# A change to a kernel

A Trainium2 kernel in raw Bass. Each change is traced through the code before it is run; then its result is given, and at the end why.

## The inputs

From the reference program:

~~~python
kernel_name = 'mk_adj_ffn_d1_adj_r2_6849b8'
~~~

The reference program's inputs, by name, type and shape:

~~~text
x: float32 [8, 1024, 128]
adj: int32 [1024, 1024]
L0_gnn_W: float32 [128, 128]
L0_gnn_a: float32 [256, 1]
L0_ffn_Wq_pk: float32 [128, 1024]
L0_ffn_pk_keys: float32 [2, 128, 8, 64]
L0_ffn_Wq: float32 [128, 1024]
L0_ffn_keys_table: float32 [131072, 128]
L0_ffn_values_table: float32 [131072, 128]
L0_ffn_Wo: float32 [1024, 128]
~~~

## The kernel

This version passes the check below. Parts that the changes do not touch are left out, as marked.

~~~python
from contextlib import ExitStack
import concourse.bass as bass
from concourse import mybir
ALU = mybir.AluOpType
ACT = mybir.ActivationFunctionType
F32 = mybir.dt.float32
BF16 = mybir.dt.bfloat16
I32 = mybir.dt.int32
U32 = mybir.dt.uint32
AX_X = mybir.AxisListType.X
P = 128
BATCH = 8
N = 1024
TILES = N // P
HEADS = 8
DK = 64
TOPK = 16
NUM_KV = P * P
KV = 2 * P
RING = 4
UNITS = TILES
PE_ROWS = 8
EPS = 1e-5
ALPHA = 0.2
BIG = 1e30
TAKEN = -3e38
STAIRS = [(0, 1, 16), (1, 1, 8), (2, 2, 5), (4, 4, 3), (8, 8, 1)]
CAND = sum(i * j for _, i, j in STAIRS)
def gat_and_product_key_attention(nc, x, adj, W, WT, a, WqpkT, keysT, Wq, table, Wo, out):
    with ExitStack() as ctx:
        def sb(name, shape, dt=F32):
            return ctx.enter_context(nc.sbuf_tensor(name, shape, dt))
        def bank(name, shape):
            return ctx.enter_context(nc.psum_tensor(name, shape, F32))
        def sem(name):
            return ctx.enter_context(nc.semaphore(name))
# ... lines 37 to 41 left out
        mask = sb("mask", [P, TILES, N])
        w_ext = sb("w_ext", [P, P + 1])
        w_t = sb("w_t", [P, P])
        a_sb = sb("a_sb", [P, 2])
        a_ext = sb("a_ext", [P, P + 1])
        w_dst = sb("w_dst", [P, P])
# ... lines 48 to 53 left out
        hnT = sb("hnT", [P, N])
        wh = sb("wh", [P, TILES, P + 1])
# ... lines 56 to 69 left out
        xt = sb("xt", [P, 2, P])
# ... lines 71 to 86 left out
        part = sb("part", [P, KV])
# ... lines 88 to 92 left out
        probT = sb("probT", [P, N])
        oT = sb("oT", [P, P])
        nmax = sb("nmax", [P, 1])
        psum_row = sb("psum_row", [P, 1])
        rz = sb("rz", [P, 1])
        R_MAX, R_M0, R_NM, R_SUM, R_RECIP, R_STD, R_RSTD = range(7)
        ps_sim = bank("ps_sim", [P, KV])
        ps_t = bank("ps_t", [P, 3, P])
        ps_w = bank("ps_w", [P, 4 * P])
        ps_s = bank("ps_s", [P, N])
        ps_p = bank("ps_p", [P, 2, 4 * P])
        ps_o = bank("ps_o", [P, 2, P])
        pw_ps = ps_w[:, 0:KV]
        wh_ps = ps_w[:, KV:KV + P + 1]
        oT_ps = ps_o[:, 0, :]
        y_ps = ps_o[:, 1, :]
        in_dma = sem("in_dma")
        adj_dma = sem("adj_dma")
        x_dma = sem("x_dma")
        out_dma = sem("out_dma")
        rows_dma = [sem(f"rows_dma{t}") for t in range(UNITS)]
        consts = sem("consts")
        dve_step = sem("dve_step")
        a_ready = sem("a_ready")
        masked = sem("masked")
        pk_mm = sem("pk_mm")
        pk_copied = sem("pk_copied")
        aux_mm = sem("aux_mm")
        aux_copied = sem("aux_copied")
# ... lines 122 to 125 left out
        hnT_copied = sem("hnT_copied")
        wh_mm = sem("wh_mm")
        wh_copied = sem("wh_copied")
# ... lines 129 to 135 left out
        g_neg = sem("g_neg")
# ... lines 137 to 143 left out
        sim_mm = sem("sim_mm")
# ... lines 145 to 151 left out
        rows_summed = sem("rows_summed")
# ... lines 153 to 169 left out
        HALVES = [1 + (t >= 4) for t in range(TILES)]
        HALVES_ALL = sum(HALVES)
        def halves(n, t):
            return n * HALVES_ALL + sum(HALVES[:t])
        wpk_t = ring[0:DK, 0, :, :].rearrange("p a b -> p (a b)")[:, 0:2 * HEADS * P] \
            .rearrange("p (m n) -> p m n", n=P)
        keys_t = ring[0:DK, 1, :, :].rearrange("p a b -> p (a b)")[:, 0:2 * HEADS * P] \
            .rearrange("p (m n) -> p m n", n=P)
        block = ctx.enter_context(nc.Block())
        @block.sync
        def _(sp):
            sp.dma_start(xin[:], x[0].rearrange("(t p) d -> p t d", p=P)).then_inc(x_dma, 16)
            sp.dma_start(w_ext[:, 0:P], W).then_inc(in_dma, 16)
            sp.dma_start(w_t[:], WT).then_inc(in_dma, 16)
            sp.dma_start(a_sb[:], a).then_inc(in_dma, 16)
            sp.dma_start(wpk_t, WqpkT).then_inc(in_dma, 16)
            sp.dma_start(keys_t, keysT).then_inc(in_dma, 16)
            sp.dma_start(wq[:], Wq.rearrange("p (h n) -> p h n", h=HEADS)).then_inc(in_dma, 16)
            sp.dma_start(wo[:], Wo.rearrange("(h p) n -> p h n", p=P)).then_inc(in_dma, 16)
            sp.dma_start(mask[:].bitcast(I32), adj.rearrange("(t p) n -> p t n", p=P)).then_inc(adj_dma, 16)
            def stores(b):
                for t in range(TILES):
                    sp.wait_ge(y_added, b * HEADS * UNITS + (HEADS - 1) * UNITS + t + 1)
                    sp.sem_inc(sp_mark, 1)
                    src = acc[:, bass.ds(b % 2, 1), t * P:(t + 1) * P].rearrange("p o n -> p (o n)")
                    dst_ = out[bass.ds(b, 1), t * P:(t + 1) * P, :].rearrange("o p n -> (o p) n")
                    sp.dma_start(dst_, src).then_inc(out_dma, 16)
            def load(b):
                sp.wait_ge(g_xn, b * TILES)
                sp.sem_inc(sp_mark, 1)
                sp.dma_start(xin[:], x[bass.ds(b, 1)].rearrange("o (t p) d -> (o p) t d", p=P)) \
                    .then_inc(x_dma, 16)
            load(1)
            with sp.Fori(2, BATCH) as b:
                load(b)
                stores(b - 2)
            stores(BATCH - 2)
            stores(BATCH - 1)
            sp.wait_ge(out_dma, BATCH * TILES * 16)
        @block.gpsimd
        def _(pool):
            nc.gpsimd.memset(ident[:], 0.0).then_inc(consts, 1)
            nc.gpsimd.memset(causal[:], 0.0).then_inc(consts, 1)
            nc.gpsimd.iota(rank_u[:], pattern=[[1, CAND], [0, TOPK]], base=0, channel_multiplier=0).then_inc(consts, 1)
            for h in range(HEADS):
                nc.gpsimd.memset(head_row[:, h:h + 1], float(h * NUM_KV)).then_inc(consts, 1)
            pool.wait_ge(consts, 3 + HEADS)
            nc.gpsimd.affine_select(out=ident[:], in_=ident[:], compare_op=ALU.not_equal, fill=1.0,
                                    base=0, pattern=[[-1, P]], channel_multiplier=1).then_inc(consts, 1)
            nc.gpsimd.affine_select(out=causal[:], in_=causal[:], compare_op=ALU.is_ge, fill=-BIG,
                                    base=0, pattern=[[-1, P]], channel_multiplier=1).then_inc(consts, 1)
            def gathers(t):
                for k in range(TOPK):
                    pool.indirect_dma_start(
                        out=ring[:, t % RING, k, :], out_offset=None, in_=table,
                        in_offset=bass.IndirectOffsetOnAxis(ap=idx[:, t, k:k + 1], axis=0),
                        bounds_check=HEADS * NUM_KV - 1, oob_is_err=True).then_inc(rows_dma[t], 16)
            for t in range(UNITS):
                pool.wait_ge(idx_ready, t + 1)
                if t == 0:
                    pool.wait_ge(pk_mm, 2)
                if t >= RING:
                    pool.wait_ge(rows_summed, t - RING + 1)
                gathers(t)
            with pool.Fori(1, BATCH * HEADS) as n:
                for t in range(UNITS):
                    pool.wait_ge(idx_ready, n * UNITS + t + 1)
                    pool.wait_ge(rows_summed, n * UNITS + t - RING + 1)
                    pool.sem_inc(pool_mark, 1)
                    gathers(t)
        @block.scalar
        def _(act):
            def projection(bn):
                act.wait_ge(hvar, bn + 1)
                nc.scalar.activation(rstd[:], mv[:, :, 1], ACT.Sqrt).then_inc(hstd, 1)
                for c in range(2):
                    act.wait_ge(hn_tp, 2 * bn + c + 1)
                    nc.scalar.copy(hnT[:, c * 512:(c + 1) * 512], ps_p[:, c, :]).then_inc(hnT_copied, 1)
                for t in range(TILES):
                    act.wait_ge(wh_mm, TILES * bn + t + 1)
                    nc.scalar.copy(wh[:, t, :], wh_ps).then_inc(wh_copied, 1)
                for c in range(2):
                    act.wait_ge(dst_mm, 2 * bn + c + 1)
                    nc.scalar.copy(dst[:, c * 512:(c + 1) * 512], ps_p[:, c, :]).then_inc(dst_copied, 1)
            def graph_exp(g):
                act.wait_ge(g_edge, g + 1)
                nc.scalar.activation(hn[:], edge[:], ACT.Exp, bias=row[:, R_NM:R_NM + 1],
                                     accum_out=row[:, R_SUM:R_SUM + 1]).then_inc(g_exp, 1)
            def graph_copy(g):
                for c in range(2):
                    act.wait_ge(g_tp, 2 * g + c + 1)
                    nc.scalar.copy(hnT[:, c * 512:(c + 1) * 512], ps_p[:, c, :]).then_inc(g_tp_copied, 1)
            def graph_elu(g):
                act.wait_ge(g_neg, g + 1)
                nc.scalar.activation(hneg[:], hneg[:], ACT.Exp).then_inc(g_elu, 1)
            def graph_sqrt(g):
                act.wait_ge(g_var, g + 1)
                nc.scalar.activation(row[:, R_STD:R_STD + 1], row[:, R_STD:R_STD + 1], ACT.Sqrt).then_inc(g_std, 1)
            def graph_keep(bn, it, g):
                act.wait_ge(g_xnT, g + 1)
                act.sem_inc(act_mark, 1)
                nc.scalar.copy(xnT[:, bass.ds(bn % 2, 1), bass.ds(it * P, P)].rearrange("p o n -> p (o n)"),
                               ps_t[:, 1, :]).then_inc(g_xnT_copied, 1)
            def choose_begin(b, a_unit, t):
                if not isinstance(a_unit, int) or a_unit >= 2:
                    act.wait_ge(q_mm, a_unit - 1)
                act.wait_ge(g_xnT_copied, b * TILES + t + 1)
                act.sem_inc(act_mark, 1)
                nc.scalar.copy(xt[:, t % 2, :],
                               xnT[:, bass.ds(b % 2, 1), t * P:(t + 1) * P].rearrange("p o n -> p (o n)")) \
                    .then_inc(xt_copied, 1)
            def choose_query(a_unit, t):
                act.wait_ge(q_mm, a_unit + 1)
                nc.scalar.mul(qT[:, t * P:(t + 1) * P], ps_t[:, 2, :], float(P) ** -0.5).then_inc(q_copied, 1)
            def choose_softmax(a_unit):
                act.wait_ge(top_ready, a_unit + 1)
                nc.scalar.activation(ew[:], top[:], ACT.Exp, bias=ntop[:, 0:1],
                                     accum_out=ewsum[:, 0:1]).then_inc(exp_top, 1)
            def query_weights(h, heads_done):
                act.wait_ge(q_mm, heads_done * UNITS)
                act.sem_inc(act_mark, 1)
                nc.scalar.copy(wq_cur[:], wq[:, bass.ds(h, 1), :].rearrange("p o n -> p (o n)")) \
                    .then_inc(wq_copied, 1)
            def diagonals(n, t):
                act.wait_ge(pw_mm, n * UNITS + t)
                act.wait_ge(idx_ready, n * UNITS + t + 1)
                for k in range(PE_ROWS):
                    nc.scalar.mul(diag[:, k, :], ident[:], wgt[:, t, k:k + 1]).then_inc(diag_ready, 1)
            def attend_begin(n, t):
                act.wait_ge(k_tp, n * UNITS + t + 1)
                nc.scalar.copy(kT[:, t * P:(t + 1) * P], ps_t[:, 0, :]).then_inc(k_copied, 1)
            def attend(n, t):
                cols = (t + 1) * P
                act.wait_ge(max_ready, n * UNITS + t + 1)
                nc.scalar.activation(prob[:, 0:cols], ps_s[:, 0:cols], ACT.Exp, bias=nmax[:, 0:1],
                                     accum_out=psum_row[:, 0:1]).then_inc(p_exp, 1)
                for c in range(HALVES[t]):
                    m = min(512, cols - 512 * c)
                    act.wait_ge(p_tp, halves(n, t) + c + 1)
                    nc.scalar.copy(probT[:, c * 512:c * 512 + m], ps_p[:, c, 0:m]).then_inc(p_copied, 1)
                act.wait_ge(o_mm, n * UNITS + t + 1)
                nc.scalar.copy(oT[:], oT_ps).then_inc(o_copied, 1)
            for g in range(4):
                act.wait_ge(pk_mm, g + 1)
                nc.scalar.copy(pk[:].rearrange("p h s n -> p (h s n)")[:, g * 512:(g + 1) * 512],
                               ps_p[:, g % 2, :]).then_inc(pk_copied, 1)
            act.wait_ge(aux_mm, 1)
            nc.scalar.copy(w_ext[:, P:P + 1], wh_ps[:, 0:1]).then_inc(aux_copied, 1)
            nc.scalar.copy(w_dst[:], wh_ps[:, 1:P + 1]).then_inc(aux_copied, 1)
            act.wait_ge(in_dma, 7 * 16)
            nc.scalar.copy(wq_cur[:], wq[:, 0, :]).then_inc(wq_copied, 1)
            projection(0)
            graph_exp(0)
            graph_copy(0)
            for it in range(TILES):
                graph_elu(it)
                if it < TILES - 1:
                    graph_exp(it + 1)
                graph_sqrt(it)
                graph_keep(0, it, it)
                if it < TILES - 1:
                    graph_copy(it + 1)
                choose_begin(0, it, it)
                choose_softmax(it)
                choose_query(it, it)
            choose_begin(0, UNITS, 0)
            diagonals(0, 0)
            query_weights(1, 1)
            def head(b, h, n, graph, ahead, first=False):
                if ahead and not first:
                    query_weights((h + 1) % HEADS, n + 1)
                for t in range(UNITS):
                    if graph:
                        g = n + TILES
                        if t == 1:
                            graph_exp(g)
                        if t == 2:
                            graph_copy(g)
                        if t == 4:
                            graph_elu(g)
                        if t == 5:
                            graph_sqrt(g)
                        if t == 6:
                            graph_keep(b + 1, h, g)
                    if t:
                        attend(n, t - 1)
                    elif not first:
                        attend(n - 1, UNITS - 1)
                    if t < UNITS - 1:
                        diagonals(n, t + 1)
                    elif ahead:
                        diagonals(n + 1, 0)
                    if ahead:
                        t1 = (t + 1) % UNITS
                        n1 = n + 1 + (t + 1) // UNITS
                        choose_begin(n1 // HEADS if graph else BATCH - 1, n1 * UNITS + t1, t1)
                        choose_softmax((n + 1) * UNITS + t)
                    attend_begin(n, t)
                    if ahead:
                        choose_query((n + 1) * UNITS + t, t)
                if not ahead:
                    attend(n, UNITS - 1)
# ... lines 372 to 380 left out
            with act.Fori(0, HEADS - 1) as h:
                head(last, h, last * HEADS + h, False, True)
            head(last, HEADS - 1, BATCH * HEADS - 1, False, False)
        @block.tensor
        def _(pe):
            def projection(bn):
                if not isinstance(bn, int):
                    pe.wait_ge(p_copied, halves((bn - 1) * HEADS, 0) - HALVES[-1])
                elif bn:
                    pe.wait_ge(g_tp_copied, 2 * TILES)
                else:
                    pe.wait_ge(pk_copied, 4)
                for c in range(2):
                    pe.wait_ge(hn_ready, TILES * bn + 4 * c + 4)
                    for j in range(4):
                        t = 4 * c + j
                        ins = nc.tensor.transpose(ps_p[:, c, j * P:(j + 1) * P], hn[:, t * P:(t + 1) * P], ident[:])
                    ins.then_inc(hn_tp, 1)
                for t in range(TILES):
                    pe.wait_ge(hnT_copied, 2 * bn + t // 4 + 1)
                    if t:
                        pe.wait_ge(wh_copied, TILES * bn + t)
                    else:
                        pe.wait_ge(g_neg, TILES * bn)
                        pe.wait_ge(aux_copied, 2)
                    nc.tensor.matmul(wh_ps, hnT[:, t * P:(t + 1) * P], w_ext[:], start=True, stop=True) \
                        .then_inc(wh_mm, 1)
                for c in range(2):
                    nc.tensor.matmul(ps_p[:, c, :], w_dst[:], hnT[:, c * 512:(c + 1) * 512],
                                     start=True, stop=True).then_inc(dst_mm, 1)
            def graph_transposes(g):
                pe.wait_ge(g_exp, g + 1)
                for c in range(2):
                    for j in range(4):
                        t = 4 * c + j
                        ins = nc.tensor.transpose(ps_p[:, c, j * P:(j + 1) * P], hn[:, t * P:(t + 1) * P], ident[:])
                    ins.then_inc(g_tp, 1)
            def graph_sum(bn, g):
                pe.wait_ge(wh_copied, TILES * (bn + 1))
                pe.wait_ge(g_neg, g)
                pe.wait_ge(g_tp_copied, 2 * g + 2)
                for j in range(TILES):
                    ins = nc.tensor.matmul(wh_ps[:, 0:P], hnT[:, j * P:(j + 1) * P], wh[:, j, 0:P],
                                           start=(j == 0), stop=(j == TILES - 1))
                ins.then_inc(g_mm, 1)
            def graph_turn(g, queries):
                pe.wait_ge(g_xn, g + 1)
                pe.wait_ge(g_xnT_copied, g)
                pe.wait_ge(q_copied, queries)
                nc.tensor.transpose(ps_t[:, 1, :], xn[:], ident[:]).then_inc(g_xnT, 1)
            def similarities(h, a_unit, t):
                pe.wait_ge(xt_copied, a_unit + 1)
                pe.wait_ge(sim_read, a_unit)
                nc.tensor.matmul(ps_sim[:], xt[:, t % 2, :],
                                 pk[:, bass.ds(h, 1), :, :].rearrange("p o s n -> p (o s n)"),
                                 start=True, stop=True).then_inc(sim_mm, 1)
            def query(a_unit, t):
                pe.wait_ge(q_copied, a_unit)
                pe.wait_ge(wq_copied, heads_made[0])
                nc.tensor.matmul(ps_t[:, 2, :], wq_cur[:], xt[:, t % 2, :], start=True, stop=True) \
                    .then_inc(q_mm, 1)
            heads_made = [1]
            def weigh(n, t, graph):
                u = n * UNITS + t
                pe.wait_ge(rows_dma[t], (n + 1) * TOPK * 16)
                pe.wait_ge(diag_ready, (u + 1) * PE_ROWS)
                pe.wait_ge(rows_summed, u)
                if t == 0:
                    pe.wait_ge(wh_copied, TILES * batch_made[0])
                if t == 4 and graph:
                    pe.wait_ge(g_neg, n + TILES + 1)
                for k in range(PE_ROWS):
                    ins = nc.tensor.matmul(pw_ps, diag[:, k, :], ring[:, t % RING, k, :],
                                           start=(k == 0), stop=(k == PE_ROWS - 1))
                ins.then_inc(pw_mm, 1)
            def scores(n, t):
                u = n * UNITS + t
                pe.wait_ge(rows_summed, u + 1)
                pe.wait_ge(q_copied, min((n + 1) * UNITS + t, BATCH * HEADS * UNITS) if isinstance(n, int)
                           else (n + 1) * UNITS + t)
                if t == 6:
                    pe.wait_ge(g_xnT_copied, graph_rows[0])
                nc.tensor.transpose(ps_t[:, 0, :], kv[:, t, 0:P], ident[:]).then_inc(k_tp, 1)
                pe.wait_ge(k_copied, u + 1)
                pe.wait_ge(p_exp, u)
# ... lines 466 to 473 left out
            batch_made = [1]
            def attend(h, n, t, graph):
                u = n * UNITS + t
                first_unit = isinstance(u, int) and u == 0
                pe.wait_ge(p_exp, u + 1)
                pe.wait_ge(p_copied, halves(n, t))
                if t == 1 and graph:
                    pe.wait_ge(g_tp_copied, graph_rows[0] * 2)
                if t == UNITS - 1 or first_unit:
                    pe.wait_ge(dst_copied, batch_made[0] * 2)
                for c in range(HALVES[t]):
                    for j in range(4 * c, min(4 * c + 4, t + 1)):
                        ins = nc.tensor.transpose(ps_p[:, c, (j % 4) * P:(j % 4 + 1) * P],
                                                  prob[:, j * P:(j + 1) * P], ident[:])
                    ins.then_inc(p_tp, 1)
                pe.wait_ge(y_added, u)
                pe.wait_ge(p_copied, halves(n, t) + HALVES[t])
                for j in range(t + 1):
                    ins = nc.tensor.matmul(oT_ps, kv[:, j, P:KV], probT[:, j * P:(j + 1) * P],
                                           start=(j == 0), stop=(j == t))
                ins.then_inc(o_mm, 1)
                pe.wait_ge(o_copied, u + 1)
                nc.tensor.matmul(y_ps, oT[:], wo[:, bass.ds(h, 1), :].rearrange("p o n -> p (o n)"),
                                 start=True, stop=True).then_inc(y_mm, 1)
            graph_rows = [None]
            pe.wait_ge(in_dma, 7 * 16)
            for g in range(4):
                if g >= 2:
                    pe.wait_ge(pk_copied, g - 1)
                for j in range(4):
                    m = 4 * g + j
                    ins = nc.tensor.matmul(ps_p[:, g % 2, j * P:(j + 1) * P], wpk_t[:, m, :], keys_t[:, m, :],
                                           start=True, stop=True)
                ins.then_inc(pk_mm, 1)
            pe.wait_ge(a_ready, 2)
            nc.tensor.matmul(wh_ps, w_t[:], a_ext[:], start=True, stop=True).then_inc(aux_mm, 1)
            pe.wait_ge(consts, 5 + HEADS)
            projection(0)
            pe.wait_ge(dst_copied, 2)
            graph_transposes(0)
            graph_sum(0, 0)
            for it in range(TILES):
                if it < TILES - 1:
                    pe.wait_ge(g_tp_copied, 2 * it + 2)
                    graph_transposes(it + 1)
                graph_turn(it, it)
                similarities(0, it, it)
                query(it, it)
                if it < TILES - 1:
                    graph_sum(0, it + 1)
            similarities(1, UNITS, 0)
            def head(b, h, n, graph, ahead, first=False):
                heads_made[0] = n + 2
                batch_made[0] = b + 2 if graph else BATCH
                graph_rows[0] = n + TILES + 1 if graph else BATCH * TILES
                for t in range(UNITS):
                    if graph and t == 3:
                        pe.wait_ge(rows_summed, n * UNITS + t)
                        graph_sum(b + 1, n + TILES)
                    weigh(n, t, graph)
                    if graph:
                        if t == 2:
                            pe.wait_ge(p_copied, halves(n, 1))
                            graph_transposes(n + TILES)
                        if t == 6:
                            graph_turn(n + TILES, (n + 1) * UNITS + t)
                    if t:
                        attend(h, n, t - 1, graph)
                    elif not first:
                        attend((h + HEADS - 1) % HEADS, n - 1, UNITS - 1, graph)
                    scores(n, t)
                    if ahead:
                        query((n + 1) * UNITS + t, t)
                        t1 = (t + 1) % UNITS
                        n1 = n + 1 + (t + 1) // UNITS
                        similarities(n1 % HEADS, n1 * UNITS + t1, t1)
                if not ahead:
                    attend(h, n, UNITS - 1, graph)
# ... lines 552 to 564 left out
        def _(dve):
            steps = [0]
            def step(ins):
                steps[0] += 1
                ins.then_inc(dve_step, 1)
                return steps[0]
            def after(count):
                dve.wait_ge(dve_step, count)
            def clear_steps():
                after(steps[0])
                dve.sem_clear(dve_step)
                steps[0] = 0
            def projection(bn):
                dve.wait_ge(x_dma, 16 * (bn + 1))
                for t in range(TILES):
                    c = step(nc.vector.bn_stats(stat[:, t, :], xin[:, t, :]))
                after(c)
                for t in range(TILES):
                    c = step(nc.vector.bn_aggr(mv[:, t, :], stat[:, t, :]))
                after(c)
                nc.vector.tensor_scalar(mv[:, :, 1], mv[:, :, 1], EPS, None, ALU.add).then_inc(hvar, 1)
                dve.wait_ge(hstd, bn + 1)
                c = step(nc.vector.reciprocal(rstd[:], rstd[:]))
                after(c)
                dve.wait_ge(g_mm, TILES * bn)
                for t in range(TILES):
                    nc.vector.tensor_scalar(hn[:, t * P:(t + 1) * P], xin[:, t, :], mv[:, t, 0:1],
                                            rstd[:, t:t + 1], ALU.subtract, ALU.mult).then_inc(hn_ready, 1)
            def graph_edges(bn, it, g):
                src = wh[:, bass.ds(it, 1), P:P + 1].rearrange("p o n -> p (o n)")
                m = mask[:, bass.ds(it, 1), :].rearrange("p o n -> p (o n)")
                dve.wait_ge(dst_copied, 2 * bn + 2)
                dve.wait_ge(g_exp, g)
                c = step(nc.vector.tensor_tensor(edge[:], dst[:], m, ALU.add))
                after(c)
                c = step(nc.vector.tensor_reduce(row[:, R_MAX:R_MAX + 1], edge[:], AX_X, ALU.max))
                c = step(nc.vector.tensor_scalar(edge[:], edge[:], src, None, ALU.add))
                after(c)
                c1 = step(nc.vector.tensor_scalar(row[:, R_M0:R_M0 + 1], row[:, R_MAX:R_MAX + 1], src, None, ALU.add))
                after(c1)
                c1 = step(nc.vector.scalar_tensor_tensor(
                    out=row[:, R_M0:R_M0 + 1], in0=row[:, R_M0:R_M0 + 1], scalar=ALPHA,
                    in1=row[:, R_M0:R_M0 + 1], op0=ALU.mult, op1=ALU.max))
                after(c1)
                c1 = step(nc.vector.tensor_scalar(row[:, R_NM:R_NM + 1], row[:, R_M0:R_M0 + 1], -1.0, None, ALU.mult))
                after(c1)
                nc.vector.scalar_tensor_tensor(out=edge[:], in0=edge[:], scalar=ALPHA, in1=edge[:],
                                               op0=ALU.mult, op1=ALU.max).then_inc(g_edge, 1)
            def graph_elu(it, g):
                dve.wait_ge(g_exp, g + 1)
                c = step(nc.vector.reciprocal(row[:, R_RECIP:R_RECIP + 1], row[:, R_SUM:R_SUM + 1]))
                after(c)
                dve.wait_ge(g_mm, g + 1)
                c = step(nc.vector.tensor_scalar(hp[:], wh_ps[:, 0:P], row[:, R_RECIP:R_RECIP + 1], None, ALU.mult))
                after(c)
                nc.vector.tensor_scalar(hneg[:], hp[:], 0.0, None, ALU.min).then_inc(g_neg, 1)
                xrow = xin[:, bass.ds(it, 1), :].rearrange("p o n -> p (o n)")
                c = step(nc.vector.scalar_tensor_tensor(out=x1[:], in0=hp[:], scalar=0.0, in1=xrow,
                                                        op0=ALU.max, op1=ALU.add))
                after(c)
            def graph_out(bn, it, g, first):
                dve.wait_ge(g_elu, g + 1)
                c = step(nc.vector.scalar_tensor_tensor(out=x1[:], in0=hneg[:], scalar=-1.0, in1=x1[:],
                                                        op0=ALU.add, op1=ALU.add))
                after(c)
                c = step(nc.vector.bn_stats(gstat[:], x1[:]))
                if not first:
                    dve.wait_ge(out_dma, 16 * TILES * (bn - 1))
                c1 = step(nc.vector.tensor_scalar(
                    acc[:, bass.ds(bn % 2, 1), bass.ds(it * P, P)].rearrange("p o n -> p (o n)"),
                    x1[:], 0.0, None, ALU.add))
                after(c)
                c = step(nc.vector.bn_aggr(gmv[:], gstat[:]))
                after(c)
                nc.vector.tensor_scalar(row[:, R_STD:R_STD + 1], gmv[:, 1:2], EPS, None, ALU.add).then_inc(g_var, 1)
            def graph_norm(g):
                dve.wait_ge(g_std, g + 1)
                c = step(nc.vector.reciprocal(row[:, R_RSTD:R_RSTD + 1], row[:, R_STD:R_STD + 1]))
                after(c)
                dve.wait_ge(g_xnT, g)
                nc.vector.tensor_scalar(xn[:], x1[:], gmv[:, 0:1], row[:, R_RSTD:R_RSTD + 1],
                                        ALU.subtract, ALU.mult).then_inc(g_xn, 1)
            row_sum = [0]
            def add_row(n, t, k):
                w = wgt[:, t, k:k + 1]
                rows = ring[:, t % RING, k, :]
                if k == PE_ROWS:
                    row_sum[0] = step(nc.vector.tensor_scalar(part[:], rows, w, None, ALU.mult))
                    return
                after(row_sum[0])
                row_sum[0] = step(nc.vector.scalar_tensor_tensor(out=part[:], in0=rows, scalar=w, in1=part[:],
                                                                 op0=ALU.mult, op1=ALU.add))
            def sum_rows(n, t):
                dve.wait_ge(pw_mm, n * UNITS + t + 1)
                if t == 0:
                    dve.wait_ge(o_mm, n * UNITS)
                after(row_sum[0])
                nc.vector.tensor_tensor(kv[:, t, :], part[:], pw_ps, ALU.add).then_inc(rows_summed, 1)
            def no_row(n, t, k):
                pass
            def choose_sets(h, t, a_unit):
                sim = [ps_sim[:, s * P:(s + 1) * P] for s in range(2)]
                dve.wait_ge(sim_mm, a_unit + 1)
                dve.sem_inc(dve_mark, 1)
                m = [step(nc.vector.max(side[:, s, 0, 0:8], sim[s])) for s in range(2)]
                for s in range(2):
                    after(m[s])
                    m[s] = step(nc.vector.match_replace(left[:, s, :], side[:, s, 0, 0:8], sim[s], TAKEN))
                for s in range(2):
                    step(nc.vector.max_index(sidx[:, s, 0:8], side[:, s, 0, 0:8], sim[s]))
                for s in range(2):
                    after(m[s])
                    m[s] = step(nc.vector.max(side[:, s, 0, 8:16], left[:, s, :]))
                for s in range(2):
                    after(m[s])
                    m[s] = step(nc.vector.max_index(sidx[:, s, 8:16], side[:, s, 0, 8:16], left[:, s, :]))
                after(m[0])
                hrow = head_row[:, bass.ds(h, 1)]
                c = step(nc.vector.tensor_scalar(side[:, 0, 1, :], sidx[:, 0, :], hrow, None, ALU.add))
                after(m[1])
                nc.vector.tensor_scalar(side[:, 1, 1, :], sidx[:, 1, :], float(P), None, ALU.mult) \
                    .then_inc(sim_read, 1)
                return c
            def choose_sums(n, t, a_unit, c, add):
                add(n, t, PE_ROWS)
                add(n, t, PE_ROWS + 1)
                dve.wait_ge(sim_read, a_unit + 1)
                after(c)
                at = 0
                for i0, ni, nj in STAIRS:
                    o = cand[:, :, at:at + ni * nj].rearrange("p c (i j) -> p c i j", j=nj)
                    s0 = side[:, 0, :, i0:i0 + ni].unsqueeze(3).broadcast_to([P, 2, ni, nj])
                    s1 = side[:, 1, :, 0:nj].unsqueeze(2).broadcast_to([P, 2, ni, nj])
                    c = step(nc.vector.tensor_tensor(o, s0, s1, ALU.add))
                    at += ni * nj
                add(n, t, PE_ROWS + 2)
                after(c)
                c = step(nc.vector.max(top[:, 0:8], cand[:, 0, :]))
                add(n, t, PE_ROWS + 3)
                after(c)
                c = step(nc.vector.match_replace(cleft[:], top[:, 0:8], cand[:, 0, :], TAKEN))
                step(nc.vector.max_index(pos[:, 0:8], top[:, 0:8], cand[:, 0, :]))
                add(n, t, PE_ROWS + 4)
                after(c)
                c = step(nc.vector.max(top[:, 8:16], cleft[:]))
                add(n, t, PE_ROWS + 5)
                after(c)
                nc.vector.tensor_scalar(ntop[:], top[:, 0:1], -1.0, None, ALU.mult).then_inc(top_ready, 1)
                c = step(nc.vector.max_index(pos[:, 8:16], top[:, 8:16], cleft[:]))
                add(n, t, PE_ROWS + 6)
                after(c)
                c = step(nc.vector.tensor_copy(posb[:], pos[:]))
                add(n, t, PE_ROWS + 7)
                after(c)
                return step(nc.vector.tensor_tensor(
                    is_at[:], rank[:], posb[:].unsqueeze(1).broadcast_to([P, CAND, TOPK]), ALU.is_equal))
            def choose_rows(t, a_unit, c):
                after(c)
                c = step(nc.vector.tensor_tensor(hot[:], is_at[:],
                                                 cand[:, 1, :].unsqueeze(2).broadcast_to([P, CAND, TOPK]), ALU.mult))
                dve.wait_ge(exp_top, a_unit + 1)
                c1 = step(nc.vector.reciprocal(ewsum[:, 1:2], ewsum[:, 0:1]))
                after(c1)
                step(nc.vector.tensor_scalar(wgt[:, t, :], ew[:], ewsum[:, 1:2], None, ALU.mult))
                after(c)
                with nc.allow_low_precision("row numbers, whole and under 2**24"):
                    nc.vector.tensor_reduce(idx[:, t, :], hot[:].rearrange("p c k -> p k c"), AX_X, ALU.add).then_inc(idx_ready, 1)
            dve.wait_ge(consts, 5 + HEADS)
            step(nc.vector.tensor_copy(rank[:], rank_u[:]))
            step(nc.vector.memset(row[:], 0.0))
            dve.wait_ge(in_dma, 7 * 16)
            nc.vector.tensor_copy(a_ext[:, 0:1], a_sb[:, 0:1]).then_inc(a_ready, 1)
            nc.vector.tensor_copy(a_ext[:, 1:P + 1], a_sb[:, 1:2].broadcast_to([P, P])).then_inc(a_ready, 1)
            projection(0)
            dve.wait_ge(adj_dma, 16)
            for t in range(TILES):
                c = step(nc.vector.tensor_scalar(mask[:, t, :], mask[:, t, :].bitcast(I32), 0, -BIG,
                                                 ALU.is_le, ALU.mult))
            after(c)
            graph_edges(0, 0, 0)
            for it in range(TILES):
                graph_elu(it, it)
                if it < TILES - 1:
                    graph_edges(0, it + 1, it + 1)
                graph_out(0, it, it, True)
                graph_norm(it)
                c = choose_sets(0, it, it)
                c = choose_sums(0, it, it, c, no_row)
                choose_rows(it, it, c)
            clear_steps()
            def row_max(n, t):
                dve.wait_ge(s_mm, n * UNITS + t + 1)
                nc.vector.tensor_reduce(nmax[:], ps_s[:, 0:(t + 1) * P], AX_X, ALU.max, negate=True) \
                    .then_inc(max_ready, 1)
            def add_head(b, n, t):
                u = n * UNITS + t
                dve.wait_ge(p_exp, u + 1)
                c = step(nc.vector.reciprocal(rz[:], psum_row[:]))
                after(c)
                dve.wait_ge(y_mm, u + 1)
                place = acc[:, bass.ds(b % 2, 1), t * P:(t + 1) * P].rearrange("p o n -> p (o n)")
                nc.vector.scalar_tensor_tensor(out=place, in0=y_ps, scalar=rz[:, 0:1], in1=place,
                                               op0=ALU.mult, op1=ALU.add).then_inc(y_added, 1)
            def head(b, h, n, graph, ahead, first=False):
                for t in range(UNITS):
                    a_unit = (n + 1) * UNITS + t
                    if ahead:
                        c = choose_sets((h + 1) % HEADS, t, a_unit)
                    if t:
                        row_max(n, t - 1)
                    elif not first:
                        row_max(n - 1, UNITS - 1)
                    dve.wait_ge(rows_dma[t], (n + 1) * TOPK * 16)
                    if ahead:
                        c = choose_sums(n, t, a_unit, c, add_row)
                        sum_rows(n, t)
                        choose_rows(t, a_unit, c)
                    else:
                        for k in range(PE_ROWS, TOPK):
                            add_row(n, t, k)
                        sum_rows(n, t)
                    if t:
                        add_head(b, n, t - 1)
                    elif not first:
                        add_head((n - 1) // HEADS, n - 1, UNITS - 1)
                    if graph:
                        g = n + TILES
                        if t == 0:
                            graph_edges(b + 1, h, g)
                        if t == 3:
                            graph_elu(h, g)
                        if t == 4:
                            graph_out(b + 1, h, g, first)
                        if t == 5:
                            graph_norm(g)
                if not ahead:
                    row_max(n, UNITS - 1)
                    add_head(b, n, UNITS - 1)
                clear_steps()
# ... lines 804 to 816 left out
def kernel(x, adj, L0_gnn_W, L0_gnn_a, L0_ffn_Wq_pk, L0_ffn_pk_keys, L0_ffn_Wq, L0_ffn_keys_table,
# ... lines 818 to 822 left out
    W = f(L0_gnn_W)
    ins = {
        "x": f(x), "adj": f(adj), "W": W, "WT": W.T, "a": f(L0_gnn_a).reshape(2, P).T,
        "WqpkT": f(L0_ffn_Wq_pk).reshape(P, 2, HEADS, DK).transpose(3, 2, 1, 0).reshape(DK, 2 * HEADS, P),
        "keysT": f(L0_ffn_pk_keys).transpose(3, 2, 0, 1).reshape(DK, 2 * HEADS, P),
        "Wq": f(L0_ffn_Wq),
        "table": np.concatenate([f(L0_ffn_keys_table), f(L0_ffn_values_table)], axis=1),
# ... lines 830 to 833 left out
    for name, v in ins.items():
        v = np.ascontiguousarray(v)
        arrays[f"in_{name}"] = v
        args.append(nc.dram_tensor(f"in_{name}", v.shape, mybir.dt.from_np(v.dtype), kind="ExternalInput").ap())
    args.append(nc.dram_tensor("out_x", (BATCH, N, P), F32, kind="ExternalOutput").ap())
# ... lines 839 to 841 left out
~~~

## The check

Each version is built for the chip and then run in the instruction-level simulator with its race detector on. The run must end, and the outputs must be finite and agree with the reference within bounds. A version can fail by a data race, a semaphore race, a deadlock, NaN or inf, wrong values, a read of memory that it has not written, or a refusal by the build. The simulator fills memory that was never written with NaN and refuses most reads of bytes that still belong to an earlier tile.

## Change 1, to the kernel above

~~~diff
--- before.py
+++ after.py
@@ -22,6 +22,8 @@
 PE_ROWS = 8
 EPS = 1e-5
 ALPHA = 0.2
+LEAD = 2
+SUMMED = UNITS - LEAD
 BIG = 1e30
 TAKEN = -3e38
 STAIRS = [(0, 1, 16), (1, 1, 8), (2, 2, 5), (4, 4, 3), (8, 8, 1)]
@@ -96,7 +98,7 @@
         psum_row = sb("psum_row", [P, 1])
         rz = sb("rz", [P, 1])
         R_MAX, R_M0, R_NM, R_SUM, R_RECIP, R_STD, R_RSTD = range(7)
-        ps_sim = bank("ps_sim", [P, KV])
+        ps_v = bank("ps_v", [P, 2, KV])
         ps_t = bank("ps_t", [P, 3, P])
         ps_w = bank("ps_w", [P, 4 * P])
         ps_s = bank("ps_s", [P, N])
@@ -104,8 +106,11 @@
         ps_o = bank("ps_o", [P, 2, P])
         pw_ps = ps_w[:, 0:KV]
         wh_ps = ps_w[:, KV:KV + P + 1]
+        ps_sim = ps_v[:, 0, :]
+        ps_part = ps_v[:, 1, :]
         oT_ps = ps_o[:, 0, :]
         y_ps = ps_o[:, 1, :]
+        w_dma = sem("w_dma")
         in_dma = sem("in_dma")
         adj_dma = sem("adj_dma")
         x_dma = sem("x_dma")
@@ -179,14 +184,14 @@
         @block.sync
         def _(sp):
             sp.dma_start(xin[:], x[0].rearrange("(t p) d -> p t d", p=P)).then_inc(x_dma, 16)
-            sp.dma_start(w_ext[:, 0:P], W).then_inc(in_dma, 16)
-            sp.dma_start(w_t[:], WT).then_inc(in_dma, 16)
-            sp.dma_start(a_sb[:], a).then_inc(in_dma, 16)
+            sp.dma_start(w_t[:], WT).then_inc(w_dma, 16)
+            sp.dma_start(a_sb[:], a).then_inc(w_dma, 16)
+            sp.dma_start(w_ext[:, 0:P], W).then_inc(w_dma, 16)
+            sp.dma_start(mask[:].bitcast(I32), adj.rearrange("(t p) n -> p t n", p=P)).then_inc(adj_dma, 16)
             sp.dma_start(wpk_t, WqpkT).then_inc(in_dma, 16)
             sp.dma_start(keys_t, keysT).then_inc(in_dma, 16)
             sp.dma_start(wq[:], Wq.rearrange("p (h n) -> p h n", h=HEADS)).then_inc(in_dma, 16)
             sp.dma_start(wo[:], Wo.rearrange("(h p) n -> p h n", p=P)).then_inc(in_dma, 16)
-            sp.dma_start(mask[:].bitcast(I32), adj.rearrange("(t p) n -> p t n", p=P)).then_inc(adj_dma, 16)
             def stores(b):
                 for t in range(TILES):
                     sp.wait_ge(y_added, b * HEADS * UNITS + (HEADS - 1) * UNITS + t + 1)
@@ -227,7 +232,7 @@
             for t in range(UNITS):
                 pool.wait_ge(idx_ready, t + 1)
                 if t == 0:
-                    pool.wait_ge(pk_mm, 2)
+                    pool.wait_ge(pk_mm, 4)
                 if t >= RING:
                     pool.wait_ge(rows_summed, t - RING + 1)
                 gathers(t)
@@ -247,7 +252,7 @@
                     nc.scalar.copy(hnT[:, c * 512:(c + 1) * 512], ps_p[:, c, :]).then_inc(hnT_copied, 1)
                 for t in range(TILES):
                     act.wait_ge(wh_mm, TILES * bn + t + 1)
-                    nc.scalar.copy(wh[:, t, :], wh_ps).then_inc(wh_copied, 1)
+                    nc.scalar.copy(wh[:, t, :], ps_p[:, t % 2, 0:P + 1]).then_inc(wh_copied, 1)
                 for c in range(2):
                     act.wait_ge(dst_mm, 2 * bn + c + 1)
                     nc.scalar.copy(dst[:, c * 512:(c + 1) * 512], ps_p[:, c, :]).then_inc(dst_copied, 1)
@@ -309,19 +314,21 @@
                     nc.scalar.copy(probT[:, c * 512:c * 512 + m], ps_p[:, c, 0:m]).then_inc(p_copied, 1)
                 act.wait_ge(o_mm, n * UNITS + t + 1)
                 nc.scalar.copy(oT[:], oT_ps).then_inc(o_copied, 1)
+            act.wait_ge(aux_mm, 1)
+            nc.scalar.copy(w_ext[:, P:P + 1], wh_ps[:, 0:1]).then_inc(aux_copied, 1)
+            nc.scalar.copy(w_dst[:], wh_ps[:, 1:P + 1]).then_inc(aux_copied, 1)
+            projection(0)
             for g in range(4):
                 act.wait_ge(pk_mm, g + 1)
                 nc.scalar.copy(pk[:].rearrange("p h s n -> p (h s n)")[:, g * 512:(g + 1) * 512],
-                               ps_p[:, g % 2, :]).then_inc(pk_copied, 1)
-            act.wait_ge(aux_mm, 1)
-            nc.scalar.copy(w_ext[:, P:P + 1], wh_ps[:, 0:1]).then_inc(aux_copied, 1)
-            nc.scalar.copy(w_dst[:], wh_ps[:, 1:P + 1]).then_inc(aux_copied, 1)
-            act.wait_ge(in_dma, 7 * 16)
+                               ps_s[:, g % 2 * 512:(g % 2 + 1) * 512]).then_inc(pk_copied, 1)
+            act.wait_ge(in_dma, 4 * 16)
             nc.scalar.copy(wq_cur[:], wq[:, 0, :]).then_inc(wq_copied, 1)
-            projection(0)
             graph_exp(0)
             graph_copy(0)
             for it in range(TILES):
+                if it >= LEAD:
+                    diagonals(0, it - LEAD)
                 graph_elu(it)
                 if it < TILES - 1:
                     graph_exp(it + 1)
@@ -333,7 +340,7 @@
                 choose_softmax(it)
                 choose_query(it, it)
             choose_begin(0, UNITS, 0)
-            diagonals(0, 0)
+            diagonals(0, SUMMED)
             query_weights(1, 1)
             def head(b, h, n, graph, ahead, first=False):
                 if ahead and not first:
@@ -356,7 +363,8 @@
                     elif not first:
                         attend(n - 1, UNITS - 1)
                     if t < UNITS - 1:
-                        diagonals(n, t + 1)
+                        if not first or t + 1 > SUMMED:
+                            diagonals(n, t + 1)
                     elif ahead:
                         diagonals(n + 1, 0)
                     if ahead:
@@ -388,23 +396,21 @@
                     pe.wait_ge(p_copied, halves((bn - 1) * HEADS, 0) - HALVES[-1])
                 elif bn:
                     pe.wait_ge(g_tp_copied, 2 * TILES)
-                else:
-                    pe.wait_ge(pk_copied, 4)
                 for c in range(2):
                     pe.wait_ge(hn_ready, TILES * bn + 4 * c + 4)
                     for j in range(4):
                         t = 4 * c + j
                         ins = nc.tensor.transpose(ps_p[:, c, j * P:(j + 1) * P], hn[:, t * P:(t + 1) * P], ident[:])
                     ins.then_inc(hn_tp, 1)
+                pe.wait_ge(hnT_copied, 2 * bn + 2)
+                if isinstance(bn, int) and bn == 0:
+                    pe.wait_ge(aux_copied, 2)
                 for t in range(TILES):
-                    pe.wait_ge(hnT_copied, 2 * bn + t // 4 + 1)
-                    if t:
-                        pe.wait_ge(wh_copied, TILES * bn + t)
-                    else:
-                        pe.wait_ge(g_neg, TILES * bn)
-                        pe.wait_ge(aux_copied, 2)
-                    nc.tensor.matmul(wh_ps, hnT[:, t * P:(t + 1) * P], w_ext[:], start=True, stop=True) \
-                        .then_inc(wh_mm, 1)
+                    if t >= 2:
+                        pe.wait_ge(wh_copied, TILES * bn + t - 1)
+                    nc.tensor.matmul(ps_p[:, t % 2, 0:P + 1], hnT[:, t * P:(t + 1) * P], w_ext[:],
+                                     start=True, stop=True).then_inc(wh_mm, 1)
+                pe.wait_ge(wh_copied, TILES * (bn + 1))
                 for c in range(2):
                     nc.tensor.matmul(ps_p[:, c, :], w_dst[:], hnT[:, c * 512:(c + 1) * 512],
                                      start=True, stop=True).then_inc(dst_mm, 1)
@@ -431,7 +437,9 @@
             def similarities(h, a_unit, t):
                 pe.wait_ge(xt_copied, a_unit + 1)
                 pe.wait_ge(sim_read, a_unit)
-                nc.tensor.matmul(ps_sim[:], xt[:, t % 2, :],
+                if isinstance(a_unit, int) and a_unit == 0:
+                    pe.wait_ge(pk_copied, 4)
+                nc.tensor.matmul(ps_sim, xt[:, t % 2, :],
                                  pk[:, bass.ds(h, 1), :, :].rearrange("p o s n -> p (o s n)"),
                                  start=True, stop=True).then_inc(sim_mm, 1)
             def query(a_unit, t):
@@ -445,8 +453,6 @@
                 pe.wait_ge(rows_dma[t], (n + 1) * TOPK * 16)
                 pe.wait_ge(diag_ready, (u + 1) * PE_ROWS)
                 pe.wait_ge(rows_summed, u)
-                if t == 0:
-                    pe.wait_ge(wh_copied, TILES * batch_made[0])
                 if t == 4 and graph:
                     pe.wait_ge(g_neg, n + TILES + 1)
                 for k in range(PE_ROWS):
@@ -496,23 +502,27 @@
                 nc.tensor.matmul(y_ps, oT[:], wo[:, bass.ds(h, 1), :].rearrange("p o n -> p (o n)"),
                                  start=True, stop=True).then_inc(y_mm, 1)
             graph_rows = [None]
-            pe.wait_ge(in_dma, 7 * 16)
+            pe.wait_ge(w_dma, 3 * 16)
+            pe.wait_ge(a_ready, 2)
+            nc.tensor.matmul(wh_ps, w_t[:], a_ext[:], start=True, stop=True).then_inc(aux_mm, 1)
+            pe.wait_ge(consts, 5 + HEADS)
+            projection(0)
+            pe.wait_ge(in_dma, 4 * 16)
             for g in range(4):
                 if g >= 2:
                     pe.wait_ge(pk_copied, g - 1)
                 for j in range(4):
                     m = 4 * g + j
-                    ins = nc.tensor.matmul(ps_p[:, g % 2, j * P:(j + 1) * P], wpk_t[:, m, :], keys_t[:, m, :],
-                                           start=True, stop=True)
+                    ins = nc.tensor.matmul(ps_s[:, (4 * (g % 2) + j) * P:(4 * (g % 2) + j + 1) * P],
+                                           wpk_t[:, m, :], keys_t[:, m, :], start=True, stop=True)
                 ins.then_inc(pk_mm, 1)
-            pe.wait_ge(a_ready, 2)
-            nc.tensor.matmul(wh_ps, w_t[:], a_ext[:], start=True, stop=True).then_inc(aux_mm, 1)
-            pe.wait_ge(consts, 5 + HEADS)
-            projection(0)
             pe.wait_ge(dst_copied, 2)
             graph_transposes(0)
             graph_sum(0, 0)
             for it in range(TILES):
+                if it >= LEAD:
+                    pe.wait_ge(g_neg, it + 1)
+                    weigh(0, it - LEAD, False)
                 if it < TILES - 1:
                     pe.wait_ge(g_tp_copied, 2 * it + 2)
                     graph_transposes(it + 1)
@@ -520,6 +530,8 @@
                 similarities(0, it, it)
                 query(it, it)
                 if it < TILES - 1:
+                    if it >= LEAD:
+                        pe.wait_ge(rows_summed, it - LEAD + 1)
                     graph_sum(0, it + 1)
             similarities(1, UNITS, 0)
             def head(b, h, n, graph, ahead, first=False):
@@ -530,7 +542,8 @@
                     if graph and t == 3:
                         pe.wait_ge(rows_summed, n * UNITS + t)
                         graph_sum(b + 1, n + TILES)
-                    weigh(n, t, graph)
+                    if not first or t >= SUMMED:
+                        weigh(n, t, graph)
                     if graph:
                         if t == 2:
                             pe.wait_ge(p_copied, halves(n, 1))
@@ -649,11 +662,12 @@
                 w = wgt[:, t, k:k + 1]
                 rows = ring[:, t % RING, k, :]
                 if k == PE_ROWS:
-                    row_sum[0] = step(nc.vector.tensor_scalar(part[:], rows, w, None, ALU.mult))
+                    row_sum[0] = step(nc.vector.tensor_scalar(ps_part, rows, w, None, ALU.mult))
                     return
                 after(row_sum[0])
-                row_sum[0] = step(nc.vector.scalar_tensor_tensor(out=part[:], in0=rows, scalar=w, in1=part[:],
-                                                                 op0=ALU.mult, op1=ALU.add))
+                row_sum[0] = step(nc.vector.scalar_tensor_tensor(
+                    out=part[:] if k == TOPK - 1 else ps_part, in0=rows, scalar=w, in1=ps_part,
+                    op0=ALU.mult, op1=ALU.add))
             def sum_rows(n, t):
                 dve.wait_ge(pw_mm, n * UNITS + t + 1)
                 if t == 0:
@@ -732,7 +746,7 @@
             dve.wait_ge(consts, 5 + HEADS)
             step(nc.vector.tensor_copy(rank[:], rank_u[:]))
             step(nc.vector.memset(row[:], 0.0))
-            dve.wait_ge(in_dma, 7 * 16)
+            dve.wait_ge(w_dma, 3 * 16)
             nc.vector.tensor_copy(a_ext[:, 0:1], a_sb[:, 0:1]).then_inc(a_ready, 1)
             nc.vector.tensor_copy(a_ext[:, 1:P + 1], a_sb[:, 1:2].broadcast_to([P, P])).then_inc(a_ready, 1)
             projection(0)
@@ -746,6 +760,12 @@
                 graph_elu(it, it)
                 if it < TILES - 1:
                     graph_edges(0, it + 1, it + 1)
+                if it >= LEAD:
+                    t = it - LEAD
+                    dve.wait_ge(rows_dma[t], TOPK * 16)
+                    for k in range(PE_ROWS, TOPK):
+                        add_row(0, t, k)
+                    sum_rows(0, t)
                 graph_out(0, it, it, True)
                 graph_norm(it)
                 c = choose_sets(0, it, it)
@@ -775,7 +795,10 @@
                     elif not first:
                         row_max(n - 1, UNITS - 1)
                     dve.wait_ge(rows_dma[t], (n + 1) * TOPK * 16)
-                    if ahead:
+                    if first and t < SUMMED:
+                        c = choose_sums(n, t, a_unit, c, no_row)
+                        choose_rows(t, a_unit, c)
+                    elif ahead:
                         c = choose_sums(n, t, a_unit, c, add_row)
                         sum_rows(n, t)
                         choose_rows(t, a_unit, c)
~~~

### Trace

1. Hunks in order.
- Constants `LEAD = 2`, `SUMMED = 6`.
- `ps_sim` bank becomes `ps_v` [P,2,256]; `ps_sim` and `ps_part` are its halves; new semaphore `w_dma`.
- SP: three loads move to `w_dma`, four stay on `in_dma`, `adj` goes earlier.
- Pool: first gather waits `pk_mm` 4.
- ACT projection: `wh` is copied from `ps_p[:, t % 2, 0:129]`.
- ACT prologue: reordered, `pk` copied from `ps_s`, early `diagonals`, then `diagonals(0, 6)`; the first head skips diagonals 1..6.
- PE projection: `wh` matmuls go into `ps_p`, waits replaced.
- `similarities` waits `pk_copied` 4 at unit 0; `weigh` loses its `wh_copied` wait.
- PE prologue: reordered, `pk` matmuls into `ps_s`, early `weigh`; the first head skips weigh 0..5.
- DVE: `add_row` accumulates in `ps_part`; `w_dma` wait; early row sums; the first head uses `no_row` for t<6.

2. Space and operands. `ps_v` is 2048 bytes, one bank. Banks: 1+1+1+2+2+1 = 8. `add_row` has one PSUM tensor input, `in1=ps_part`, and writes fp32. `sum_rows` reads `part` (SBUF, written at k=15) and `pw_ps`. All operands are legal.

3. DMA counts. `w_dma` gets 48 and is waited at 48. `in_dma` gets 64 and is waited at 64. Only full counts are waited. The ACT write of `w_ext[:, P]` follows `aux_mm`, which follows `w_dma`. The gathers overwrite ring slots 0 and 1 only after `pk_mm` 4, when all 16 matmuls have finished.

4. PE projection. Does a `wh` matmul overwrite a `ps_p` bank under a reader? `hnT_copied >= 2bn+2` covers both transpose copies. Matmul t waits `wh_copied >= 8bn+t-1`, so copy t-2 of the same bank is done. The `dst` matmuls wait for all eight copies. `wh_ps` is no longer written here, so the removed `g_neg` and `wh_copied` waits guarded nothing that remains. `graph_sum(0,0)` follows `aux_copied` 2.

5. `pk` in `ps_s`. Group g waits `pk_copied >= g-1`, and the banks alternate. `similarities` at unit 0 waits `pk_copied` 4 before any scores. The score matmuls are left out.

6. Bank `ps_w` in the prologue. `weigh(0,it-2)` waits `g_neg >= it+1`, so the DVE read of `wh_ps` for row it is done. `graph_sum(0,it+1)` waits `rows_summed >= it-1`, so the read of `pw_ps` is done. Both groups open with `start`, one after the other. At t=6 of the first head `weigh` waits `rows_summed` 6. No overlap arises.

7. Deadlock in the prologue, it=2. ACT `diagonals(0,0)` waits `pw_mm` 0 and `idx_ready` 1. PE `weigh(0,0)` needs `g_neg` 3, `rows_dma[0]` 256 and `diag_ready` 8. `g_neg` 3 needs `g_mm` 3 from `graph_sum(0,2)` of trip 1. DVE `graph_edges(0,3,3)` waits `g_exp` 3, raised in ACT trip 1. `sum_rows(0,0)` waits `pw_mm` 1. At it=6, `gathers(4)` needs `rows_summed` 1, raised at it=2. At it=7, t=5 needs `rows_summed` 2. After the loop `diagonals(0,6)` needs `pw_mm` 6, given at it=7. In the first head, diagonal 7 waits `pw_mm` 7 at ACT t=6, from PE `weigh(0,6)`. The totals stay 8 per head, and no cycle appears.

8. Bank `ps_v` in the prologue. Can a `similarities` write overlap DVE work on `ps_part`? On DVE trip it the `add_row` calls precede `graph_norm(it)`, chained through `after(row_sum)`, `sum_rows` and the later step waits. PE `similarities(0,it,it)` follows `graph_turn`, which waits `g_xn >= it+1`. The adds of trip it+1 follow `choose_sets(0,it,it)`, which waits `sim_mm >= it+1`. The prologue is ordered both ways.

9. Bank `ps_v` in the heads. DVE at unit t, with a = 8(n+1)+t: `choose_sets` waits `sim_mm >= a+1` and raises `sim_read` to a+1; `choose_sums` then runs eight adds in `ps_part`, and `sum_rows` raises `rows_summed` to 8n+t+1. PE at unit t issues `similarities` for unit a+1, whose own waits are only `xt_copied` and `sim_read`. That alone would allow a collision: the Trainium skill, "PSUM — Partial Sum Buffer", states that two engines on one bank and quadrant collide even on disjoint columns. But `scores(n, t)` comes earlier in PE order and begins `pe.wait_ge(rows_summed, u + 1)`. The increment sits on the `tensor_tensor` behind `after(row_sum[0])`, so the k=15 add, the last reader of `ps_part`, has completed. For n=1, t=3, PE waits 12, raised after that unit's adds. The next adds follow `choose_sets` waiting for that matmul's `sim_mm`. In the first head with t<6 there are no adds; t=6 and 7 follow the general pattern. In the last head, `ahead` is false and no `similarities` is issued; the last one (unit 511) was waited by `choose_sets`. The collision is excluded.

10. Early `rows_summed` in the first head: what did `scores(0,t)` waiting on it formerly cover? For t<6 the wait is now already met. `ps_sim` stays guarded by `sim_read`. `kv[:, t]` was written earlier. `graph_sum(1, 8)` at t=3 waits `rows_summed` 3 (met), `g_neg` 8 and `g_tp_copied`; the last `pw_ps` read of the prologue raised `rows_summed` 6. PE has waited only 5 inside `weigh(0,5)`. Is the read for tile 5 ordered? It precedes `graph_norm(7)` on DVE through step waits, and PE `graph_turn(7)` waited `g_xn` 8. Ordered.

11. `wgt` and `idx` overwrites in the first head. `choose_rows(t, 8+t)` rewrites `wgt[:, t]`, read by `diagonals(0,t)`. It waits `exp_top >= 9+t`; the diagonals for t<=6 ran on ACT in the prologue, and each fed a `weigh` whose sum DVE waited for (t<6). For t=6, `sum_rows` waits `pw_mm` 7. `idx[:, t]` is protected by `dve.wait_ge(rows_dma[t], 256)`.

12. Ring slots across the first head. Gather (1,0) into slot 0 waits `rows_summed >= 8+0-4+1 = 5`, so tile 4 has been consumed. Gather (1,1) waits 6, and (1,2) waits 7. `gathers(6)` waits 3 and `gathers(7)` waits 4. Does (1,2) waiting for 7 block a needed gather? Tiles 6 and 7 were issued earlier. `rows_dma[0]` passes 256 only after `idx_ready` 9, which follows the DVE wait for 256; PE waited it in `weigh(0,0)` before raising `pw_mm` 1.

13. `ps_w` at first head t=6. `weigh(0,6)` writes the bank; the DVE read of `wh_ps` in `graph_elu(h, 8)` at t=3 was guarded by `t == 4 and graph: wait g_neg`, and `weigh(0,4)` is now skipped. Is it still ordered? `weigh` precedes `graph_turn(8)` at t=6. But PE `attend(0, 4)` at t=5 waits `y_added` 4 and `p_exp` 5. `y_added` 4 is raised by `add_head(0,3)` at DVE t=4, after `graph_elu` at t=3, which ends in `after(c)`. The read is complete.

14. Later `projection` calls in `ps_p` depend on left-out call sites; the printed waits match the bank use.

15. No fault follows from the printed lines. The riskiest new access is `ps_part` beside the `similarities` matmul in bank `ps_v`, closed by `pe.wait_ge(rows_summed, u + 1)` in `scores`. The version is expected to pass.

Verdict before the run: it passes the check (chance of passing: 66 in 100).

### Result

The version failed with a data race.

~~~text
PsumBankConflict: PSUM bank conflict (core 0): DVE WRITE(ps_v) and the earlier PE WRITE(ps_v) both use PSUM bank 0, partitions 0-31, and nothing orders them: the earlier instruction is PE instruction #13093 and engine DVE is only synchronized with PE instructions through #13091.
Prior Instruction I-5126 :  PE Matmult out=[dt.float32@ps_v_set:[[512, 128], [1, 256]]] in=[dt.float32@pk_set:R[PE_tmp_5124][[2048, 128], [1, 256]], dt.float32@xt_set:[[256, 128], [1, 128]]] start_tensor_calc=True stop_tensor_calc=True tile_size=(128, 128) tile_position=(0, 0)  update:S[sim_mm]++1
Current Instruction I-9179 : DVE TensorScalarPtr wait:S[rows_dma0]>=16384 out=[dt.float32@ps_v_set+256:[[512, 128], [1, 256]]] in=[dt.float32@ring_set+2048:[[16384, 128], [1, 256]], dt.float32@wgt_set+8:[[128, 128], [1, 1]]] op0=AluOpType.mult reverse0=False op1=AluOpType.bypass reverse1=False apply_transpose=False is_tensor_scalar_addr=False is_scalar_tensor_tensor=False is_tensor_tensor_scan=False negate_second_output=False  update:S[dve_step]++1
~~~

## Trying a fix

The message sets DVE's write of `ps_v` at offset 256, the k=8 `add_row` into `ps_part`, against a PE write of the `ps_sim` half. The DVE wait `rows_dma0 >= 16384` is 64 * 256, so n=63, t=0, the head with `ahead` false. PE head n=62 at t=7 computes n1=64 and issues `similarities` for unit 512. Step 9 takes unit 511 as the last. `choose_sets` stops at 511, so nobody waits for `sim_mm` 513. DVE's latest PE wait, `s_mm` in `row_max(62, 7)`, precedes that matmul, as #13091 precedes #13093. Moving the accumulation into `ps_part` exposed this spare matmul. The repair can make DVE wait for it before the last head's first add. Skipping the matmul would need a conditional in PE's shared head code, likely traced inside a loop.

~~~diff
--- before.py
+++ after.py
@@ -804,4 +804,6 @@
                         choose_rows(t, a_unit, c)
                     else:
+                        if t == 0:
+                            dve.wait_ge(sim_mm, a_unit + 1)
                         for k in range(PE_ROWS, TOPK):
                             add_row(n, t, k)
~~~

At n=63, t=0, `a_unit` is 512, so DVE waits for `sim_mm` 513, the spare matmul's own increment. No later `similarities` exists, so one wait covers all eight units. The new risk is a deadlock: that matmul needs `xt_copied` 513 and `sim_read` 512, and both follow from head 62's work without this DVE wait. The count is exact: 8 + 1 in the prologue and 63 * 8 in heads. A later hidden fault remains possible. Chance of passing: 88 in 100.

The patched version passed the check.

The run confirms that one wait for `sim_mm` 513 removes the conflict and that no deadlock follows; the patched version was not run on a chip. It cures the fault with no more order than needed, giving up only an overlap of the spare matmul with the last head's first add. PE could instead skip unit 512, whose result nothing reads. Reading #13091 as the `s_mm` matmul rests on left-out lines of `scores`. The calls of `head` on PE and DVE are left out too: that head 62 looks ahead and head 63 does not is read from ACT's printed calls, and the wait for `sim_mm` 513 that ended agrees with it.

## Why change 1 failed

The deciding rule is in the Trainium skill, "PSUM — Partial Sum Buffer": two engines on one bank and quadrant collide even on disjoint columns. Before the change the spare matmul was harmless: `ps_sim` had its own bank and `part` lay in SBUF, so no `add_row` met it. On a chip (not run), an overlap would raise `PSUM_COLLISION` and mostly drop the VectorE write.

The trace in hindsight. Step 9 examined the right bank and cited the right rule, then closed on a miscount: "In the last head, `ahead` is false and no `similarities` is issued; the last one (unit 511) was waited by `choose_sets`." It took PE's last unit to equal DVE's last `a_unit` without evaluating `n1 = n + 1 + (t + 1) // UNITS` at t=7. The step's own statement that PE issues unit a+1 already implied one unit more. Step 15 inherited the error: `pe.wait_ge(rows_summed, u + 1)` orders the matmul after earlier adds, not later adds after the matmul. The trace named no second fault, and the run of the patched version showed none.

To carry over. When a change puts a second engine's buffer into a PSUM bank that a look-ahead matmul writes, count the matmul's increments to the last trip and compare with the highest value the other engine waits for, including the final branch that skips the usual consumer. A matmul beyond that value is safe only if something else orders it against that engine's accesses to the same quadrants of the bank.
